# # Half-sized block moves at both ends of the cross-attention pipeline, with the prologue and last group reordered

A Trainium2 kernel in raw Bass, reviewed for correctness before it was run.

## The reference

~~~python
import numpy as np
import jax
import jax.numpy as jnp
def _softmax(x, axis=-1):
    return jax.nn.softmax(x, axis=axis)
def _gelu(x):
    return jax.nn.gelu(x, approximate=True)
def _silu(x):
    return jax.nn.silu(x)
def _sigmoid(x):
    return jax.nn.sigmoid(x)
def _layernorm(x, axis=-1, eps=1e-05):
    m = jnp.mean(x, axis=axis, keepdims=True)
    v = jnp.var(x, axis=axis, keepdims=True)
    return (x - m) / jnp.sqrt(v + eps)
def _scatter_add(tgt, idx, src, axis=0):
    return tgt.at[idx].add(src)
def _segment_sum(src, seg, n):
    return jax.ops.segment_sum(src, seg, n)
kernel_name = 'mk_perceiver_d1_seqx_r8_eabc8b'
def setup_inputs(seed: int=0):
    np.random.seed(seed)
    _w = jnp.asarray
    def _rec_inputs():
        import jax
        import jax.numpy as jnp
        _rk = jax.random.key(seed)
        x = -0.0003929 + 0.9999 * jax.random.normal(jax.random.fold_in(_rk, 1), (2, 128, 256), jnp.float32)
        _lenS = 128 - jax.random.randint(jax.random.fold_in(_rk, 7), (2,), 0, max(1, 128 // 4) + 1, jnp.int32)
        _lenS2 = 2048 - jax.random.randint(jax.random.fold_in(_rk, 8), (2,), 0, max(1, 2048 // 4) + 1, jnp.int32)
        _ctx_1024P = jax.random.normal(jax.random.fold_in(_rk, 11), (2, 16, 128), jnp.float32)
        _ctx_1024c = jax.random.dirichlet(jax.random.fold_in(_rk, 511), 0.3 * jnp.ones((16,), jnp.float32), (2, 2048))
        _ctx_1024t = jnp.einsum('bsk,bkd->bsd', _ctx_1024c, _ctx_1024P)
        _ctx_1024t = _ctx_1024t * jax.lax.rsqrt(jnp.mean(jnp.square(_ctx_1024t)) + 1e-12) * 0.953939
        ctx_1024 = -0.000494167 + 1.00018 * (_ctx_1024t + 0.3 * jax.random.normal(jax.random.fold_in(_rk, 611), (2, 2048, 128), jnp.float32))
        _validS = jnp.arange(128)[None, :] < _lenS[:, None]
        _validS2 = jnp.arange(2048)[None, :] < _lenS2[:, None]
        _causal = jnp.tril(jnp.ones((128, 128), dtype=bool))
        mask_BxS2_bf1 = jnp.ones((2, 2048), dtype=bool)
        return (x, ctx_1024, mask_BxS2_bf1)
    x, ctx_1024, mask_BxS2_bf1 = _rec_inputs()
    def _L0_xattn_setup():
        import jax, jax.numpy as jnp
        import numpy as np
        N_HEADS = 16
        N_KV_HEADS = 8
        HEAD_DIM = 128
        D_TEXT = 256
        D_VISION = 128
        GROUPS = N_HEADS // N_KV_HEADS
        key = jax.random.key(seed)
        ks = jax.random.split(key, 6)
        B, T_text, T_vis = (4, 256, 72)
        text_hidden = jax.random.normal(ks[0], (B, T_text, D_TEXT), dtype=jnp.float32)
        vision_tokens = jax.random.normal(ks[1], (B, T_vis, D_VISION), dtype=jnp.float32)
        vision_mask = jnp.ones((B, T_vis), dtype=bool)
        s = 0.02
        Wq = jax.random.normal(ks[2], (D_TEXT, N_HEADS * HEAD_DIM), dtype=jnp.float32) * s
        Wk = jax.random.normal(ks[3], (D_VISION, N_KV_HEADS * HEAD_DIM), dtype=jnp.float32) * s
        Wv = jax.random.normal(ks[4], (D_VISION, N_KV_HEADS * HEAD_DIM), dtype=jnp.float32) * s
        Wo = jax.random.normal(ks[5], (N_HEADS * HEAD_DIM, D_TEXT), dtype=jnp.float32) * s
        return {'text_hidden': text_hidden, 'vision_tokens': vision_tokens, 'vision_mask': vision_mask, 'Wq': Wq, 'Wk': Wk, 'Wv': Wv, 'Wo': Wo}
    _L0_xattn_all = _L0_xattn_setup()
    _L0_xattn_in = {k: v for k, v in _L0_xattn_all.items() if k in ('Wq', 'Wk', 'Wv', 'Wo')}
    del _L0_xattn_all
    def _L0_attn_setup():
        import jax, jax.numpy as jnp
        import numpy as np
        B, SQ, HIDDEN = (2, 256, 256)
        HEADS, GROUPS, KVC = (16, 4, 128)
        HPG = HEADS // GROUPS
        LAYER_INDEX = 1
        SCALE = KVC ** (-0.5)
        key = jax.random.key(seed)
        k1, k2, k3, k4 = jax.random.split(key, 4)
        return {'x': jax.random.normal(k1, (B, SQ, HIDDEN), jnp.float32), 'w_q': jax.random.normal(k2, (HIDDEN, HEADS * KVC), jnp.float32) * 0.02, 'w_kv': jax.random.normal(k3, (HIDDEN, 2 * GROUPS * KVC), jnp.float32) * 0.02, 'w_dense': jax.random.normal(k4, (HEADS * KVC, HIDDEN), jnp.float32) * 0.02}
    _L0_attn_all = _L0_attn_setup()
    _L0_attn_in = {k: v for k, v in _L0_attn_all.items() if k in ('w_q', 'w_kv', 'w_dense')}
    del _L0_attn_all
    def _L0_ffn_setup():
        import jax, jax.numpy as jnp
        import numpy as np
        B, S, H = (1, 128, 256)
        F = 128
        E = 16
        K = 2
        NS = 1
        ROUTE_SCALE = 1.0
        key = jax.random.key(seed)
        ks = jax.random.split(key, 8)
        def w(k, shape, fan_in):
            return jax.random.normal(k, shape, jnp.float32) * fan_in ** (-0.5)
        return {'hidden_states': jax.random.normal(ks[0], (B, S, H), jnp.float32), 'gate_w': w(ks[1], (H, E), H), 'expert_bias': jnp.zeros((E,), jnp.float32), 'shared_gate_w': w(ks[2], (H, F * NS), H), 'shared_up_w': w(ks[3], (H, F * NS), H), 'shared_down_w': w(ks[4], (F * NS, H), F * NS), 'experts_gate_up': w(ks[5], (E, H, 2 * F), H), 'experts_down': w(ks[6], (E, F, H), F)}
    _L0_ffn_all = _L0_ffn_setup()
    _L0_ffn_in = {k: v for k, v in _L0_ffn_all.items() if k in ('gate_w', 'expert_bias', 'shared_gate_w', 'shared_up_w', 'shared_down_w', 'experts_gate_up', 'experts_down')}
    del _L0_ffn_all
    return {'x': x, 'ctx_1024': ctx_1024, 'mask_BxS2_bf1': mask_BxS2_bf1, 'L0_xattn_Wq': _L0_xattn_in['Wq'], 'L0_xattn_Wk': _L0_xattn_in['Wk'], 'L0_xattn_Wv': _L0_xattn_in['Wv'], 'L0_xattn_Wo': _L0_xattn_in['Wo'], 'L0_attn_w_q': _L0_attn_in['w_q'], 'L0_attn_w_kv': _L0_attn_in['w_kv'], 'L0_attn_w_dense': _L0_attn_in['w_dense'], 'L0_ffn_gate_w': _L0_ffn_in['gate_w'], 'L0_ffn_expert_bias': _L0_ffn_in['expert_bias'], 'L0_ffn_shared_gate_w': _L0_ffn_in['shared_gate_w'], 'L0_ffn_shared_up_w': _L0_ffn_in['shared_up_w'], 'L0_ffn_shared_down_w': _L0_ffn_in['shared_down_w'], 'L0_ffn_experts_gate_up': _L0_ffn_in['experts_gate_up'], 'L0_ffn_experts_down': _L0_ffn_in['experts_down']}
def reference(x, ctx_1024, mask_BxS2_bf1, L0_xattn_Wq, L0_xattn_Wk, L0_xattn_Wv, L0_xattn_Wo, L0_attn_w_q, L0_attn_w_kv, L0_attn_w_dense, L0_ffn_gate_w, L0_ffn_expert_bias, L0_ffn_shared_gate_w, L0_ffn_shared_up_w, L0_ffn_shared_down_w, L0_ffn_experts_gate_up, L0_ffn_experts_down):
    import jax
    import jax.numpy as jnp
    def _L0_xattn_ref(text_hidden, vision_tokens, vision_mask, Wq, Wk, Wv, Wo):
        import jax, jax.numpy as jnp
        import numpy as np
        N_HEADS = 16
        N_KV_HEADS = 8
        HEAD_DIM = 128
        D_TEXT = 256
        D_VISION = 128
        GROUPS = N_HEADS // N_KV_HEADS
        B, T_text, _ = text_hidden.shape
        T_vis = vision_tokens.shape[1]
        scale = jnp.float32(np.sqrt(HEAD_DIM))
        q = (text_hidden @ Wq).reshape(B, T_text, N_HEADS, HEAD_DIM).transpose(0, 2, 1, 3)
        k = (vision_tokens @ Wk).reshape(B, T_vis, N_KV_HEADS, HEAD_DIM).transpose(0, 2, 1, 3)
        v = (vision_tokens @ Wv).reshape(B, T_vis, N_KV_HEADS, HEAD_DIM).transpose(0, 2, 1, 3)
        k = jnp.repeat(k, GROUPS, axis=1)
        v = jnp.repeat(v, GROUPS, axis=1)
        scores = jnp.einsum('bhtd,bhsd->bhts', q, k) / scale
        mask = vision_mask[:, None, None, :]
        scores = jnp.where(mask, scores, -jnp.inf)
        attn = jax.nn.softmax(scores, axis=-1)
        attn = jnp.nan_to_num(attn, nan=0.0)
        out = jnp.einsum('bhts,bhsd->bhtd', attn, v)
        out = out.transpose(0, 2, 1, 3).reshape(B, T_text, N_HEADS * HEAD_DIM)
        return out @ Wo
    def _L0_attn_ref(x, w_q, w_kv, w_dense):
        import jax, jax.numpy as jnp
        import numpy as np
        B, SQ, HIDDEN = (2, 256, 256)
        HEADS, GROUPS, KVC = (16, 4, 128)
        HPG = HEADS // GROUPS
        LAYER_INDEX = 1
        SCALE = KVC ** (-0.5)
        b, sq, _ = x.shape
        sk = sq
        q = jnp.einsum('bsh,he->bse', x, w_q).reshape(b, sq, GROUPS, HPG, KVC)
        kv = jnp.einsum('bsh,he->bse', x, w_kv)
        k, v = jnp.split(kv, 2, axis=-1)
        k = k.reshape(b, sk, GROUPS, KVC)
        v = v.reshape(b, sk, GROUPS, KVC)
        scores = jnp.einsum('bqgpd,bkgd->bgqpk', q, k) * (SCALE / LAYER_INDEX)
        scores = scores.astype(jnp.float32) * LAYER_INDEX
        causal = jnp.arange(sq)[:, None] >= jnp.arange(sk)[None, :]
        scores = jnp.where(causal[None, None, :, None, :], scores, -jnp.inf)
        probs = jax.nn.softmax(scores, axis=-1).astype(x.dtype)
        ctx = jnp.einsum('bgqpk,bkgd->bqgpd', probs, v).reshape(b, sq, HEADS * KVC)
        return jnp.einsum('bse,eh->bsh', ctx, w_dense)
    def _L0_ffn_ref(hidden_states, gate_w, expert_bias, shared_gate_w, shared_up_w, shared_down_w, experts_gate_up, experts_down):
        import jax, jax.numpy as jnp
        import numpy as np
        B, S, H = (1, 128, 256)
        F = 128
        E = 16
        K = 2
        NS = 1
        ROUTE_SCALE = 1.0
        b, s, h = hidden_states.shape
        x = hidden_states.reshape(-1, h)
        T = x.shape[0]
        router_logits = (x @ gate_w).astype(jnp.float32)
        scores = jax.nn.sigmoid(router_logits)
        _, selected = jax.lax.top_k(scores + expert_bias[None, :], K)
        top_scores = jnp.take_along_axis(scores, selected, axis=1)
        top_scores = top_scores / (top_scores.sum(-1, keepdims=True) + 1e-20)
        top_scores = top_scores * ROUTE_SCALE
        shared = jax.nn.silu(x @ shared_gate_w) * (x @ shared_up_w) @ shared_down_w
        comb = jnp.zeros((T, E), jnp.float32).at[jnp.arange(T)[:, None], selected].add(top_scores)
        routed = jnp.zeros_like(x)
        for e in range(E):
            gu = x @ experts_gate_up[e]
            g, u = jnp.split(gu, 2, axis=-1)
            routed = routed + comb[:, e:e + 1] * (jax.nn.silu(g) * u @ experts_down[e])
        return (shared + routed).reshape(b, s, h)
    x = x + _L0_xattn_ref(_layernorm(x, axis=-1), ctx_1024, mask_BxS2_bf1, L0_xattn_Wq, L0_xattn_Wk, L0_xattn_Wv, L0_xattn_Wo)
    x = x + _L0_attn_ref(_layernorm(x, axis=-1), L0_attn_w_q, L0_attn_w_kv, L0_attn_w_dense)
    x = x + _L0_ffn_ref(_layernorm(x, axis=-1), L0_ffn_gate_w, L0_ffn_expert_bias, L0_ffn_shared_gate_w, L0_ffn_shared_up_w, L0_ffn_shared_down_w, L0_ffn_experts_gate_up, L0_ffn_experts_down)
    return x
_drawn_inputs = setup_inputs
def setup_inputs(seed=0):
    import zlib
    import numpy as np
    out = dict(_drawn_inputs(seed))
    spreads = {'L0_ffn_expert_bias': (0.0, 0.1)}
    factors = {'L0_xattn_Wq': 3.14, 'L0_xattn_Wk': 3.142}
    for name, (base, spread) in spreads.items():
        noise = np.random.default_rng([zlib.crc32(name.encode()), seed]).standard_normal(out[name].shape)
        drawn = base * np.exp(spread * noise) if base else spread * noise
        out[name] = jnp.asarray(drawn.astype(out[name].dtype))
    for name, factor in factors.items():
        out[name] = (out[name] * factor).astype(out[name].dtype)
    return out
~~~

## The kernel before

This version passed the check below.

Parts that the change does not touch are left out, as marked.

~~~python
from contextlib import ExitStack
import concourse.bass as bass
from concourse import mybir
ALU = mybir.AluOpType
ACT = mybir.ActivationFunctionType
AX = mybir.AxisListType
F32 = mybir.dt.float32
F32R = mybir.dt.float32r
U8 = mybir.dt.uint8
BF16 = mybir.dt.bfloat16
P = 128
NEG = -1e38
FAR = 3e38
EPS = 1e-5
def after(eng, sem, value):
    if not isinstance(value, int) or value > 0:
        eng.wait_ge(sem, value)
def later(g):
    return not isinstance(g, int) or g > 0
def perceiver_layer(nc, x, ctx_tokens, key_mask, xq_w, xk_w, xv_w, xo_w, sq_w, skv_w, sd_w,
                    gate_w, expert_bias, sh_gate_w, sh_up_w, sh_down_w, ex_gu_w, ex_down_w, out):
    B, T, H = x.shape
    _, KEYS, VIS = ctx_tokens.shape
    assert B == 2 and T == P and VIS == P and H == 2 * P
    HB = H // P
    XH = xq_w.shape[1] // P
    G = xk_w.shape[1] // P
    J = XH // G
    NBLK = KEYS // P
    CH = 512
    NCH = KEYS // CH
    SCALE = float(P) ** -0.5
    SH = sq_w.shape[1] // P
    R = skv_w.shape[1] // (2 * P)
    HR = SH // R
    E = gate_w.shape[1]
    F = ex_down_w.shape[1]
    RING = 4
    assert J == 2 and NCH == 4 and HR == 4 and F == P and E % RING == 0
    QD = 4
    LN = P // QD
    PAIR = 2 * CH
    BEATS = B * J * 2
    NB = G * BEATS
    SLOTS = 4
    ROUTER_STEPS = 20
    LAST = B * G - 1
    assert BEATS == 8 and KEYS == 2 * PAIR and NBLK == 16
    NOKEY = -SCALE * NEG / 2
# ... lines 50 to 60 left out
    with ExitStack() as stack:
        def sb(name, shape, dt=F32):
            return stack.enter_context(nc.sbuf_tensor(name, shape, dt))
        def sem(name):
            return stack.enter_context(nc.semaphore(name))
# ... lines 66 to 81 left out
        with nc.sbuf_tensor("first_pT", [P, J, NBLK, P], F32) as first:
# ... lines 83 to 156 left out
        pair = [stack.enter_context(nc.psum_tensor(f"pair{i}", [P, PAIR], F32)) for i in range(2)]
        rest_banks = [stack.enter_context(nc.psum_tensor(f"bank{i}", [P, CH], F32)) for i in range(4, 8)]
        bank = [pair[i // 2][:, i % 2 * CH:(i % 2 + 1) * CH] for i in range(4)] + [v[:] for v in rest_banks]
        X_BANK = bank[0:2]
        O_BANK = [bank[4][:, p * J * T:(p + 1) * J * T] for p in range(B)]
        O_FINAL = bank[3][:, 0:J * T]
        YO_BANK, WQK_BANK, Q_BANK = bank[5], bank[6], bank[7]
        D_LAST = (bank[7], bank[1])
        TURN2_LAST = (bank[0], bank[2])
        CTX_BANK = [bank[i] for i in (2, 3, 4, 5, 4, 5, 4, 5)]
        TURN_BANK = [bank[i] for i in (7, 6, 0, 1, 7, 6, 0, 1)]
        FIRST_BANK = [bank[i] for i in (7, 6, 4, 5, 7, 6, 5, 4)]
# ... lines 169 to 172 left out
        def hi_block(c, i):
            return pT_hi[:, c].rearrange("p (q j k t) -> p k j q t", q=QD, j=J, k=4)[:, i]
        def lo_block(p, blk):
            return pT[p].rearrange("p q j k t -> p k j q t")[:, blk]
        def turned_block(f, s):
            return (ctxT_hi, ctxT_lo)[s][:, f // 4, f % 4 * CH:(f % 4 + 1) * CH]
        GU, DWN, D_END = bank[0:2], (bank[3], bank[4], bank[5], bank[7]), (bank[2], bank[6])
# ... lines 180 to 183 left out
        consts = sem("consts")
        mask_ready = sem("mask_ready")
        ln_stat, ln_pow, xn_ready = sem("ln_stat"), sem("ln_pow"), sem("xn_ready")
        xnT_psum, xnT_hi_ready, xnT_ready = sem("xnT_psum"), sem("xnT_hi_ready"), sem("xnT_ready")
        xnT_whole = sem("xnT_whole")
        wq_hi_ready, wq_ready = sem("wq_hi_ready"), sem("wq_ready")
        ctxT_psum, ctxT_hi_ready, ctxT_lo_ready = sem("ctxT_psum"), sem("ctxT_hi_ready"), sem("ctxT_lo_ready")
        ctx_hi_ready, ctx_lo_ready = sem("ctx_hi_ready"), sem("ctx_lo_ready")
        wv_hi_ready, wv_ready, wo_hi_ready, wo_ready = (
            sem("wv_hi_ready"), sem("wv_ready"), sem("wo_hi_ready"), sem("wo_ready"))
        wkT_psum, wkT_hi_ready, wkT_ready = sem("wkT_psum"), sem("wkT_hi_ready"), sem("wkT_ready")
        q_psum, q_hi_ready, q_ready = sem("q_psum"), sem("q_hi_ready"), sem("q_ready")
        qk_psum, qk_hi_ready, qk_lo_ready = sem("qk_psum"), sem("qk_hi_ready"), sem("qk_lo_ready")
        scores, masked, exps, turned = sem("scores"), sem("masked"), sem("exps"), sem("turned")
        landed = [sem(f"landed{b}") for b in range(B)]
        pT_hi_ready, pT_lo_ready = sem("pT_hi_ready"), sem("pT_lo_ready")
        final_psum, final_hi_ready, final_lo_ready = sem("final_psum"), sem("final_hi_ready"), sem("final_lo_ready")
        odd_lo_ready = sem("odd_lo_ready")
        vo_psum, vT_ready, vo_hi_ready, vo_ready = sem("vo_psum"), sem("vT_ready"), sem("vo_hi_ready"), sem("vo_ready")
        av, final_av = sem("av"), sem("final_av")
        rden_step, some_key_ready = sem("rden_step"), sem("some_key_ready")
        first_psum, first_ready = sem("first_psum"), sem("first_ready")
        q0_psum = [sem(f"q0_psum{b}") for b in range(B)]
        q0_ready = [sem(f"q0_ready{b}") for b in range(B)]
        wkT0_psum, wkT0_ready, qk0_psum = sem("wkT0_psum"), sem("wkT0_ready"), sem("qk0_psum")
        oT_hi_ready, oT_ready, y_psum, yT_hi_ready, yT_ready, out_psum, added = (
            sem("oT_hi_ready"), sem("oT_ready"), sem("y_psum"), sem("yT_hi_ready"), sem("yT_ready"),
            sem("out_psum"), sem("added"))
        ld_wq2, ld_wkv2, ld_wd2 = [sem(f"ld_wq2_{i}") for i in range(2)], sem("ld_wkv2"), sem("ld_wd2")
        ld_wd2_last, wd2_last_hi_ready = sem("ld_wd2_last"), sem("wd2_last_hi_ready")
        wq2_hi_ready, wk2_hi_ready, wd2_hi_ready = sem("wq2_hi_ready"), sem("wk2_hi_ready"), sem("wd2_hi_ready")
# ... lines 215 to 223 left out
            sem("p2T_psum"), sem("p2T_ready"), sem("c2_psum"), sem("c2_hi_ready"), sem("c2_ready"),
            sem("d2_psum"), sem("added2"))
        ld_gate = sem("ld_gate")
        ld_gu = [sem(f"ld_gu{i}") for i in range(RING)]
        ld_dn = [sem(f"ld_dn{i}") for i in range(RING)]
        gu_hi_ready, gu_ready = sem("gu_hi_ready"), sem("gu_ready")
        dn_hi_ready, dn_ready, h_hi_ready, h_lo_ready = (
            sem("dn_hi_ready"), sem("dn_ready"), sem("h_hi_ready"), sem("h_lo_ready"))
        logits, gate_exp, route_step = sem("logits"), sem("gate_exp"), sem("route_step")
        gu_psum, silu_ready, h_ready, down_psum, added3 = (
            sem("gu_psum"), sem("silu_ready"), sem("h_ready"), sem("down_psum"), sem("added3"))
        stored = sem("stored")
        def move(eng, p, a, q):
            eng.dma_start(pT[p][LN * q:LN * (q + 1), a].bitcast(F32),
                          blocks[p][LN * a:LN * (a + 1), q]).then_inc(landed[p], 16)
        block = stack.enter_context(nc.Block())
        @block.sync
        def _(sp):
            sp.dma_start(resid[:], x_v).then_inc(ld_x, 16)
            def load_wq(g):
                if isinstance(g, int) and g == 1:
                    sp.wait_ge(q0_psum[0], 1)
                elif not isinstance(g, int) or g:
                    sp.wait_ge(wq_ready, g - 1)
                sp.dma_start(wq[:], xq_v[g]).then_inc(ld_wq, 16)
            def load_wk(g):
                if isinstance(g, int) and g == 1:
                    sp.wait_ge(wkT0_psum, 1)
                elif not isinstance(g, int) or g:
                    sp.wait_ge(wkT_psum, g - 1)
                sp.dma_start(wk[:], xk_v[g]).then_inc(ld_wk, 16)
            def load_o(g):
                after(sp, wo_ready, g)
                sp.dma_start(wv[:], xv_v[g]).then_inc(ld_wv, 16)
                sp.dma_start(wo[:], xo_v[g]).then_inc(ld_wo, 16)
# ... lines 259 to 261 left out
            def load_ctx(c):
                p, k = divmod(c, NCH)
                sp.dma_start(ctx_raw[:, c * CH:(c + 1) * CH],
                             ctx_v[1 - p, :, k * CH:(k + 1) * CH]).then_inc(ld_ctx[c], 16)
            load_wq(0)
            load_wk(0)
            for c in range(NCH):
                load_ctx(c)
            load_mask(0)
            for c in range(NCH, B * NCH):
                load_ctx(c)
            load_mask(1)
            load_wq(1)
            load_wk(1)
            load_o(0)
            sp.dma_start(gatew[:], gate_w.rearrange("(k p) e -> p k e", p=P)).then_inc(ld_gate, 16)
            sp.dma_start(bias_b[:, 0, :], expert_bias.rearrange("(a e) -> a e", a=1).broadcast_to([P, E])
                         ).then_inc(ld_gate, 16)
            def move_blocks(g, p):
                after(sp, av, 4 * (2 * g + p - 1))
                sp.wait_ge(turned, 2 * (2 * g + p) + 2)
                for r in range(QD):
                    for q in range(QD):
                        move(sp, p, q, (q + r) % QD)
            load_wq(2)
            load_wk(2)
            load_wq(3)
            with sp.Fori(1, G - 3) as g:
                move_blocks(g - 1, 1)
                load_wk(g + 2)
                move_blocks(g, 0)
                load_wq(g + 3)
                load_o(g)
            for g in range(G - 3, G):
                move_blocks(g - 1, 1)
                if g + 2 < G:
                    load_wk(g + 2)
                if g == G - 1:
                    load_o(g)
                move_blocks(g, 0)
                if g != G - 1:
                    load_o(g)
            def load_q(r):
                after(sp, wq2_ready, r - 1)
                sp.dma_start(wq2_of[r % 2][0].rearrange("p (k e) -> p k e", k=HB), sq_v[r]).then_inc(ld_wq2[r % 2], 16)
            def load_kv(r):
                after(sp, wv2_ready, r)
                after(sp, wk2_ready, r)
                for i in range(2):
                    sp.dma_start(wkv2.rearrange("p (k s e) -> p k s e", k=HB, s=2)[:, :, i, :],
                                 skv_v[r, i]).then_inc(ld_wkv2, 16)
            def load_d(r):
                if isinstance(r, int) and r == R - 1:
                    sp.wait_ge(wq2_ready, R - 1)
                    dst, done = wq2, ld_wd2_last
                else:
                    after(sp, wd2_ready, r)
                    dst, done = wd2, ld_wd2
                sp.dma_start(dst.rearrange("p (h n) -> p h n", h=HR), sd_v[r]).then_inc(done, 16)
            sp.wait_ge(landed[1], 256 * (G - 1))
            load_q(0)
            load_kv(0)
            load_d(0)
            sp.wait_ge(landed[0], 256 * (G - 1))
            load_q(1)
            sp.dma_start(ring_gu[:, 0, :, 0:F], sh_gate_w.rearrange("(k p) f -> p k f", p=P)).then_inc(ld_gu[0], 16)
# ... lines 328 to 353 left out
        def _(pool):
# ... lines 355 to 366 left out
            def power(b, n):
                pool.wait_ge(ln_stat, 3 * (B * n + (b if n else 1 - b) + 1))
                pool.tensor_tensor(rstd[:, b], var_eps[:, b], minus_half[:], ALU.pow).then_inc(ln_pow, 1)
            def rest(dst, src, hi, ready):
                pool.tensor_tensor(dst, src, hi.bitcast(F32), ALU.subtract).then_inc(ready, 1)
            def rest_wq(g):
                pool.wait_ge(wq_hi_ready, g)
                rest(wq_lo[:], wq[:], wq_hi[:], wq_ready)
# ... lines 375 to 391 left out
            def ctx_rest(b):
                pool.wait_ge(ctx_hi_ready, NCH * (b + 1))
                rest(ctx_lo[:, b].rearrange("p i d -> p (i d)"), ctx_raw[:, b * KEYS:(b + 1) * KEYS],
                     ctx_hi[:, b].rearrange("p i d -> p (i d)"), ctx_lo_ready)
            def mask(b):
                pool.wait_ge(ld_mask[b], 16)
                for k in range(NCH):
                    pool.tensor_scalar(mask_bias[:, b, k * CH:(k + 1) * CH].rearrange("p (i q) -> p i q", q=P),
                                       mask8[:, b].rearrange("p (q i) -> p i q", i=NBLK)[:, 4 * k:4 * k + 4, :],
                                       -1.0, -NEG, ALU.add, ALU.mult).then_inc(mask_ready, 1)
            power(1, 0)
            power(0, 0)
            mask(0)
            pool.wait_ge(xnT_hi_ready, B)
            pool.tensor_tensor(xnT_lo[:].rearrange("p k t -> p (k t)"), xnT[:].rearrange("p k t -> p (k t)"),
                               xnT_hi[:].rearrange("p k t -> p (k t)").bitcast(F32),
                               ALU.subtract).then_inc(xnT_ready, B)
            rest_wq(1)
            mask(1)
            ctx_rest(0)
            rest_wq(2)
            ctx_rest(1)
            rest_o(0)
            rest_wq(3)
            for c in range(4):
                rest_p(1, 1, c)
            with pool.Fori(2, G - 2) as g:
                beats(g, True)
            for g in range(G - 2, G):
                beats(g, False)
            for c in (0, 2):
                rest_p(LAST - 1, 0, c)
            def split_q(r):
                pool.wait_ge(wq2_hi_ready, r + 1)
                raw, hi, lo = wq2_of[r % 2]
                rest(lo, raw, hi, wq2_ready)
            def split_k(r):
                pool.wait_ge(wk2_hi_ready, r + 1)
                rest(wk2_lo, wk2, wk2_hi, wk2_ready)
            def split_d(r):
                if isinstance(r, int) and r == R - 1:
                    pool.wait_ge(wd2_last_hi_ready, 1)
                    rest(wq2_lo, wq2, wq2_hi, wd2_ready)
                else:
                    pool.wait_ge(wd2_hi_ready, r + 1)
                    rest(wd2_lo, wd2, wd2_hi, wd2_ready)
# ... lines 438 to 484 left out
        def _(pe):
# ... lines 486 to 498 left out
            def xn_transpose(b, n, dst):
                pe.wait_ge(xn_ready, B * n + (b if n else 1 - b) + 1)
                for k in range(HB):
                    last = pe.transpose(dst[:, k * P:(k + 1) * P], xn[:, b, k * P:(k + 1) * P], ident[:])
                last.then_inc(xnT_psum, 1)
            def wk_transpose(g):
                pe.wait_ge(ld_wk, 16 * (g + 1))
                after(pe, qk_lo_ready, 2 * g)
                pe.transpose(WQK_BANK[:, 0:P], wk[:], ident[:]).then_inc(wkT_psum if later(g) else wkT0_psum, 1)
            def q_project(g, j):
                if j == 0:
# ... lines 510 to 518 left out
            def q_fold(g):
                pe.wait_ge(wkT_ready, g)
                pe.wait_ge(q_ready, g)
                product(WQK_BANK[:], (wkT_hi[:], wkT_lo[:]), (qT_hi[:], qT_lo[:]), True, True).then_inc(qk_psum, 1)
            def score(g, m):
                p, j, h = m // 4, m // 2 % 2, m % 2
                if m % 4 == 0:
# ... lines 526 to 533 left out
                last.then_inc(scores, 1)
            def attend(u, p, c):
                pe.wait_ge(pT_lo_ready, 4 * (u - 1) + c + 1)
                dst = O_BANK[p].rearrange("p (j q t) -> p j q t", j=J, q=QD)
                for i in range(4):
                    blk = 4 * c + i
                    last = product(dst, (ctx_hi[:, p, blk], ctx_lo[:, p, blk]),
                                   (hi_block(c, i), lo_block(p, blk)), blk == 0, blk == NBLK - 1)
                last.then_inc(av, 1)
            def attend_blocks(first, end):
                dst = O_BANK[0].rearrange("p (j q t) -> p j q t", j=J, q=QD)
                for blk in range(first, end):
# ... lines 546 to 552 left out
                    if i == 3:
                        last.then_inc(av, 1)
            def y_project(n, g):
                pe.wait_ge(wv_ready, g + 1)
                pe.wait_ge(oT_ready, n + 1)
                after(pe, added, 2 * n)
                product(YO_BANK[:, 0:J * T], (wv_hi[:], wv_lo[:]), (oT_hi[:], oT_lo[:]),
                        True, True).then_inc(y_psum, 1)
            def out_project(n, g):
                pe.wait_ge(wo_ready, g + 1)
                pe.wait_ge(yT_ready, n + 1)
# ... lines 564 to 623 left out
            def q0_fold(b):
# ... lines 625 to 627 left out
                pe.matmul(WQK_BANK[:, cols], wkT0, q0[:, cols], start=True, stop=True
                          ).then_inc(qk_psum if b == 0 else qk0_psum, 1)
            def score_half(m, i):
                dst = bank[2 * (m % 2) + i]
# ... lines 632 to 634 left out
            def turn_first(f):
# ... lines 636 to 643 left out
                for i in range(4):
                    cols = slice((4 * c + i) * P, (4 * c + i + 1) * P)
                    last = pe.transpose(FIRST_BANK[f][:, i * P:(i + 1) * P], probs[:, j, cols], ident[:])
                last.then_inc(turned if c == 3 else first_psum, 1)
            def attend_first(first, end):
                pe.wait_ge(first_ready, 2 * J * 2)
                dst = O_BANK[0].rearrange("p (j t) -> p j t", j=J)
                for blk in range(first, end):
                    last = pe.matmul(dst, ctx_raw[:, blk * P:(blk + 1) * P], first_pT[:, :, blk, :],
                                     start=(blk == 0), stop=(blk == NBLK - 1))
                    if blk % 4 == 3:
                        last.then_inc(av, 1)
            pe.matmul(Q_BANK[:], ones[:, 0:P], ones[:], start=True, stop=True)
            busy(3)
# ... lines 658 to 690 left out
            pe.wait_ge(ctxT_lo_ready, 2 * NCH)
            score(0, 5)
            turn_first(4)
            turn_first(5)
            score(0, 6)
            turn_first(6)
            turn_first(7)
            pe.wait_ge(first_ready, 5)
            q_project(1, 0)
            q_project(1, 1)
            pe.wait_ge(first_ready, 6)
            wk_transpose(1)
            score(0, 7)
            q_fold(1)
            attend_first(0, 4)
            score(1, 0)
            score(1, 1)
            attend_first(4, 10)
            score(1, 2)
            attend_first(10, 12)
            score(1, 3)
            attend_first(12, 16)
            score(1, 4)
            y_project(0, 0)
            score(1, 5)
            q_project(2, 0)
            q_project(2, 1)
            wk_transpose(2)
            score(1, 6)
            out_project(0, 0)
            q_fold(2)
            score(1, 7)
            pe.wait_ge(ctx_lo_ready, B)
            attend(1, 1, 0)
            attend(1, 1, 1)
            with pe.Fori(2, G - 1) as g:
                for m in range(BEATS):
                    beat(g, m, True, True, True)
            def turn_final(f):
                j, c = f // 4, f % 4
                pe.wait_ge(exps, 4 * (G - 1) + 2 + j + 1)
                if f in (2, 3):
                    pe.wait_ge(masked, NB - 1)
                if f >= 4:
                    pe.wait_ge(final_lo_ready, f - 3)
                for i in range(4):
                    cols = slice((4 * c + i) * P, (4 * c + i + 1) * P)
                    last = pe.transpose(TURN_BANK[f][:, i * P:(i + 1) * P], probs[:, j, cols], ident[:])
                last.then_inc(final_psum, 1)
            def attend_final(c):
                pe.wait_ge(final_lo_ready, 4 + c + 1)
                dst = O_FINAL.rearrange("p (j t) -> p j t", j=J)
                for i in range(4):
                    blk = 4 * c + i
                    last = product(dst, (ctx_hi[:, 1, blk], ctx_lo[:, 1, blk]),
                                   (ctxT_hi[:, :, blk * P:(blk + 1) * P], ctxT_lo[:, :, blk * P:(blk + 1) * P]),
                                   blk == 0, blk == NBLK - 1)
                last.then_inc(final_av, 1)
            for m in range(BEATS - 1):
                beat(G - 1, m, False, True, True)
            score(G - 1, BEATS - 1)
            for f in range(4):
                turn_final(f)
# ... lines 754 to 756 left out
            QA, QB, KV, D_BANK = bank[0], bank[1], bank[2], bank[7]
            SC, PC = bank[3:5], bank[5:7]
            XT = [(xnT_hi[:, k, :], xnT_lo[:, k, :]) for k in range(HB)]
            def keep_warm(where, count):
                for _ in range(count):
                    pe.matmul(where, pT_hi[:, 0, 0:P], pT_hi[:, 0, 0:CH], start=True, stop=True)
            def query(r, head, cols, done):
                dst, h = (QA, QB)[head // 2], head % 2
                _, hi, lo = wq2_of[r % 2]
# ... lines 766 to 770 left out
                if h == 1:
                    last.then_inc(done, 1)
            def first_query(head, cols):
                dst, (_, hi, lo) = QA[:, cols], wq2_of[0]
# ... lines 775 to 781 left out
            def queries2(r, cols):
                pe.wait_ge(wq2_ready, r + 1)
                for head in range(HR):
                    query(r, head, cols, (qa_psum, qb_psum)[head // 2])
            def keys_values2(r, cols, done):
                pe.wait_ge(wk2_ready, r + 1)
                pe.wait_ge(wv2_ready, r + 1)
# ... lines 789 to 794 left out
                for b in range(cols.start // T, cols.stop // T):
                    for k in range(HB):
                        last = pe.matmul(KV[:, (B + b) * P:(B + b + 1) * P], xnT[:, k, b * T:(b + 1) * T],
                                         wv2[:, k], start=(k == 0), stop=(k == HB - 1))
                last.then_inc(done, 1)
            def scores2(r, b):
                for h in range(HR):
                    if h == HR // 2:
                        pe.wait_ge(qb_ready if r or b else first_qb_ready, r + 1)
                    mm = pe.matmul(SC[b][:, h * P:(h + 1) * P], q2T[:, h, b * T:(b + 1) * T],
                                   k2T[:, b * T:(b + 1) * T], start=True, stop=True)
# ... lines 806 to 960 left out
        def _(act):
# ... lines 962 to 976 left out
            def xnT_copy_whole(b, n, rows):
                act.wait_ge(xnT_ready, B * n + b + 1)
                act.activation(xnT[:, :, b * T:(b + 1) * T], rows, ACT.Copy).then_inc(xnT_whole, 1)
            def wkT_copy(g):
                act.wait_ge(wkT_psum, g)
                act.activation(wkT_hi[:], WQK_BANK[:, 0:P], ACT.Copy).then_inc(wkT_hi_ready, 1)
            def q_copy(g):
                act.wait_ge(q_psum, g)
                act.activation(qT_hi[:], Q_BANK[:], ACT.Copy).then_inc(q_hi_ready, 1)
            def fold_copy(g, p):
                if p == 0 and not later(g):
                    act.wait_ge(qk0_psum, 1)
                elif p == 0 or not later(g):
                    act.wait_ge(qk_psum, g + 1)
                if p == 1:
                    act.wait_ge(qk_lo_ready, 2 * g + 1)
                b = 1 - p
                after(act, scores, BEATS * (g - 1) + 4 * (p + 1))
                act.activation(qk_hi[:, p].rearrange("p j t -> p (j t)"), WQK_BANK[:, b * J * T:(b + 1) * J * T],
                               ACT.Copy).then_inc(qk_hi_ready, 1)
            def wq_round(g):
                after(act, q_psum, g - 1)
                act.wait_ge(ld_wq, 16 * (g + 1))
                act.activation(wq_hi[:], wq[:], ACT.Copy).then_inc(wq_hi_ready, 1)
            def o_round(g):
                after(act, out_psum, 2 * g)
                act.wait_ge(ld_wv, 16 * (g + 1))
                act.activation(wv_hi[:], wv[:], ACT.Copy).then_inc(wv_hi_ready, 1)
                act.wait_ge(ld_wo, 16 * (g + 1))
                act.activation(wo_hi[:], wo[:], ACT.Copy).then_inc(wo_hi_ready, 1)
            def exp_row(g, row):
                p, j = row // J, row % J
                act.wait_ge(masked, BEATS * g + 2 * row + 2)
                act.activation(probs[:, j], probs[:, j], ACT.Exp, bias=lowest[:, p, j, 1:2], scale=-1.0,
                               accum_out=den[:, p, j:j + 1]).then_inc(exps, 1)
            def p_round(g, p, c):
                u = 2 * g + p
                if c == 0:
                    act.wait_ge(landed[p], 256 * (g + p))
                after(act, av, 4 * (u - 1) + c + 1 if not isinstance(u, int) or u else 0)
                act.activation(hi_slot(c), chunk(p, c).bitcast(F32), ACT.Copy).then_inc(pT_hi_ready, 1)
            def oT_copy(n, src, p, done, count):
                if isinstance(n, int):
                    act.wait_ge(some_key_ready, p + 1)
                act.wait_ge(done, count)
                act.activation(oT_hi[:], src, ACT.Copy, scale=some_key[:, p]).then_inc(oT_hi_ready, 1)
            def yT_copy(n):
                act.wait_ge(y_psum, n + 1)
                act.activation(yT_hi[:], YO_BANK[:, 0:J * T], ACT.Copy).then_inc(yT_hi_ready, 1)
            def oT_unit(u, p):
                oT_copy(u, O_BANK[p], p, av, 4 * (u + 1))
            def group(g, wq_on, fold_on, out_on, last=False):
                fold_copy(g, 1)
                p_round(g - 1, 0, 0)
                p_round(g - 1, 0, 1)
                if out_on:
                    oT_unit(2 * (g - 2) + 1, 1)
                p_round(g - 1, 0, 2)
                exp_row(g, 0)
                if out_on:
                    yT_copy(2 * (g - 2) + 1)
                if fold_on:
                    q_copy(g + 1)
                    wkT_copy(g + 1)
                p_round(g - 1, 0, 3)
                if wq_on:
                    wq_round(g + 2)
                exp_row(g, 1)
                o_round(g - 1)
                if last:
                    oT_unit(2 * (g - 1), 0)
                p_round(g - 1, 1, 0)
                p_round(g - 1, 1, 1)
                if not last:
                    oT_unit(2 * (g - 1), 0)
                p_round(g - 1, 1, 2)
                if fold_on:
                    fold_copy(g + 1, 0)
                yT_copy(2 * (g - 1))
                exp_row(g, 2)
                p_round(g - 1, 1, 3)
                if not last:
                    exp_row(g, 3)
            def final_hi(f):
                act.wait_ge(final_psum, f + 1)
                act.activation(turned_block(f, 0), TURN_BANK[f], ACT.Copy).then_inc(final_hi_ready, 1)
            def copy_first(f):
                j, c = f // 4, f % 4
                if c == 3:
                    act.wait_ge(turned, j + 1)
                else:
                    act.wait_ge(first_psum, 3 * j + c + 1)
                act.activation(first_pT[:, j, 4 * c:4 * c + 4].rearrange("p k t -> p (k t)"),
# ... lines 1070 to 1093 left out
            fold_copy(0, 1)
            ctx_round(1)
            ctx_chunk(5)
            wq_round(1)
            exp_row(0, 0)
            ctx_chunk(6)
            ctx_chunk(7)
            exp_row(0, 1)
            for f in range(4):
                copy_first(f)
            ctx_round(2)
            copy_first(4)
            copy_first(5)
            ctx_round(3)
            exp_row(0, 2)
            copy_first(6)
            copy_first(7)
            q_copy(1)
            wkT_copy(1)
            wq_round(2)
            ctx_round(NCH)
            ctx_round(NCH + 1)
            fold_copy(1, 0)
            exp_row(0, 3)
            fold_copy(1, 1)
            ctx_round(NCH + 2)
            ctx_round(NCH + 3)
            o_round(0)
            exp_row(1, 0)
            exp_row(1, 1)
            oT_unit(0, 0)
            wq_round(3)
            yT_copy(0)
            p_round(0, 1, 0)
            q_copy(2)
            wkT_copy(2)
            p_round(0, 1, 1)
            exp_row(1, 2)
            fold_copy(2, 0)
            p_round(0, 1, 2)
            p_round(0, 1, 3)
            exp_row(1, 3)
            with act.Fori(2, G - 2) as g:
                group(g, True, True, True)
            group(G - 2, False, True, True)
            group(G - 1, False, False, True, last=True)
            final_hi(0)
            final_hi(1)
            exp_row(G - 1, 3)
            for f in range(2, 8):
                final_hi(f)
            act.wait_ge(vo_psum, 1)
            act.activation(wk[:], bank[2][:, 0:P], ACT.Copy).then_inc(vT_ready, 1)
            p_round(G - 1, 0, 0)
            oT_unit(LAST - 2, 1)
            p_round(G - 1, 0, 1)
            yT_copy(LAST - 2)
            act.wait_ge(vo_psum, 2)
            act.activation(wq_hi[:].rearrange("p k e -> p (k e)"), bank[2][:], ACT.Copy).then_inc(vo_hi_ready, 1)
            p_round(G - 1, 0, 2)
            p_round(G - 1, 0, 3)
            act.wait_ge(ld_wq2[0], 16)
            act.wait_ge(final_av, 2)
# ... lines 1157 to 1165 left out
            QA, KV, PC = bank[0], bank[2], bank[5:7]
# ... lines 1167 to 1184 left out
            def group2(r, before, behind):
# ... lines 1186 to 1193 left out
                if r == 1:
                    for s in range(RING):
                        act.wait_ge(ld_gu[s], 32 if s == 0 else 16)
                        act.activation(gu_hi[:, s], ring_gu[:, s].rearrange("p k f -> p (k f)"),
                                       ACT.Copy).then_inc(gu_hi_ready, 1)
# ... lines 1199 to 1216 left out
            act.wait_ge(first_q, 1)
            act.activation(q2T[:, 0:2, 0:T], q_half(slice(0, T)), ACT.Copy).then_inc(first_qk_ready, 1)
            act.wait_ge(first_kv, 1)
            act.activation(k2T[:, 0:T], KV[:, 0:T], ACT.Copy).then_inc(first_qk_ready, 1)
            xnT_rows = xnT_copy(1, 1, WQK_BANK)
            xnT_copy_whole(1, 1, xnT_rows)
            act.wait_ge(qa_psum, 1)
            act.activation(q2T[:, 0:2, T:2 * T], q_half(slice(T, 2 * T)), ACT.Copy).then_inc(qa_ready, 1)
            exps2(0, 0)
            act.wait_ge(kv2_psum, 1)
# ... lines 1227 to 1270 left out
        def _(dve):
# ... lines 1272 to 1278 left out
            def norm_apply(b, n):
                dve.wait_ge(ln_pow, B * n + (b if n else 1 - b) + 1)
                after(dve, xnT_psum, B * (n - 1) + b + 1)
                dve.tensor_scalar(xn[:, b, :], resid[:, b, :], meanvar[:, b, 0:1], rstd[:, b],
# ... lines 1283 to 1299 left out
            def rest_of(lo, src, hi, hi_ready, count, ready):
                dve.wait_ge(hi_ready, count + 1)
                dve.tensor_tensor(lo[:], src[:, 0:lo.shape[1]], hi[:].bitcast(F32), ALU.subtract).then_inc(ready, 1)
            def wkT_rest(g):
                rest_of(wkT_lo, WQK_BANK, wkT_hi, wkT_hi_ready, g - 1, wkT_ready)
            def q_rest(g):
                rest_of(qT_lo, Q_BANK, qT_hi, q_hi_ready, g - 1, q_ready)
            def denominators(u, p):
# ... lines 1308 to 1314 left out
            def mask_pair(g, m):
                def count(v):
                    return v if isinstance(v, int) else dve.to_reg(v)
                M = BEATS * g + m
# ... lines 1319 to 1332 left out
            def turn(g, row):
# ... lines 1334 to 1337 left out
                dve.transpose(blocks[p][:, :, j].rearrange("p q k t -> p k q t"),
                              probs[:, j].rearrange("p (k q t) -> p k q t", q=QD, t=LN)).then_inc(turned, 1)
            def oT_rest(n, src, p):
                dve.wait_ge(oT_hi_ready, n + 1)
# ... lines 1342 to 1395 left out
            QB, KV, D_BANK = bank[1], bank[2], bank[7]
            SC, PC = bank[3:5], bank[5:7]
            def first_qb(b, done, count, ready):
                cols = slice(b * T, (b + 1) * T)
                dve.wait_ge(done, count)
                dve.tensor_copy(q2T[:, 2:4, cols],
                                QB[:].rearrange("p (h t) -> p h t", h=2)[:, :, cols]).then_inc(ready, 1)
# ... lines 1403 to 1451 left out
            dve.wait_ge(mask_ready, B * NCH)
            mask_pair(0, 5)
            any_key(1)
            mask_pair(0, 6)
            q_rest(1)
            wkT_rest(1)
            mask_pair(0, 7)
            fold_rest(1, 0)
            turn(0, 2)
            turn(0, 3)
            mask_pair(1, 0)
            fold_rest(1, 1)
            denominators(0, 0)
            mask_pair(1, 1)
            mask_pair(1, 2)
            mask_pair(1, 3)
            dve.wait_ge(ctxT_psum, B * NCH)
            dve.wait_ge(ctx_hi_ready, B * NCH)
            dve.wait_ge(ctx_lo_ready, B)
            dve.wait_ge(av, 4)
            turn(1, 0)
            oT_rest(0, O_BANK[0], 0)
            turn(1, 1)
            mask_pair(1, 4)
            yT_rest(0)
            denominators(1, 1)
            mask_pair(1, 5)
            q_rest(2)
            wkT_rest(2)
            mask_pair(1, 6)
            fold_rest(2, 0)
            mask_pair(1, 7)
            turn(1, 2)
            turn(1, 3)
            with dve.Fori(2, G - 1) as g:
                group(g, True, True)
            group(G - 1, False, True, last=True)
            for f in range(2):
                final_lo(f)
            add_out(LAST - 3, LAST - 3, 0)
            denominators(LAST - 1, 0)
            for f in range(2, 8):
                final_lo(f)
            oT_rest(LAST - 2, O_BANK[1], 1)
# ... lines 1496 to 1660 left out
_INS = ['x', 'ctx_1024', 'mask_BxS2_bf1', 'L0_xattn_Wq', 'L0_xattn_Wk', 'L0_xattn_Wv', 'L0_xattn_Wo',
# ... lines 1662 to 1664 left out
_OUTS = [((2, 128, 256), 'float32')]
def kernel(**inputs):
# ... lines 1667 to 1672 left out
    for name in _INS:
        a = _np.ascontiguousarray(inputs[name])
        arrays[f"in_{name}_dram"] = a
        args.append(nc.dram_tensor(f"in_{name}_dram", a.shape, _mybir.dt.from_np(a.dtype), kind="ExternalInput").ap())
    for i, (shape, dtype) in enumerate(_OUTS):
        dt = _mybir.dt.from_np(_np.dtype(dtype))
        args.append(nc.dram_tensor(f"out_{i}_dram", shape, dt, kind="ExternalOutput").ap())
# ... lines 1680 to 1684 left out
~~~

## The change

For the second batch's unit of the first group and of group `G - 2`, the SBUF-to-SBUF move of the transposed probabilities is split into two halves of eight key blocks. The first half signals a new semaphore, `half_landed`, so ScalarE can begin rounding chunks 0 and 1 while the second half is still travelling. The prologue of PE, ACT, DVE and Pool is reordered so that the next group's query work and the first attend chunk run earlier. The last group now uses the same `oT_unit` position as the other groups.

~~~diff
--- before.py
+++ after.py
@@ -195,8 +195,9 @@
         q_psum, q_hi_ready, q_ready = sem("q_psum"), sem("q_hi_ready"), sem("q_ready")
         qk_psum, qk_hi_ready, qk_lo_ready = sem("qk_psum"), sem("qk_hi_ready"), sem("qk_lo_ready")
         scores, masked, exps, turned = sem("scores"), sem("masked"), sem("exps"), sem("turned")
         landed = [sem(f"landed{b}") for b in range(B)]
+        half_landed = sem("half_landed")
         pT_hi_ready, pT_lo_ready = sem("pT_hi_ready"), sem("pT_lo_ready")
         final_psum, final_hi_ready, final_lo_ready = sem("final_psum"), sem("final_hi_ready"), sem("final_lo_ready")
         odd_lo_ready = sem("odd_lo_ready")
         vo_psum, vT_ready, vo_hi_ready, vo_ready = sem("vo_psum"), sem("vT_ready"), sem("vo_hi_ready"), sem("vo_ready")
@@ -235,8 +236,12 @@
         stored = sem("stored")
         def move(eng, p, a, q):
             eng.dma_start(pT[p][LN * q:LN * (q + 1), a].bitcast(F32),
                           blocks[p][LN * a:LN * (a + 1), q]).then_inc(landed[p], 16)
+        def move_half(eng, a, q, half, done):
+            keys = slice(half * NBLK // 2, (half + 1) * NBLK // 2)
+            eng.dma_start(pT[1][LN * q:LN * (q + 1), a, :, keys].bitcast(F32),
+                          blocks[1][LN * a:LN * (a + 1), q, :, keys]).then_inc(done, 16)
         block = stack.enter_context(nc.Block())
         @block.sync
         def _(sp):
             sp.dma_start(resid[:], x_v).then_inc(ld_x, 16)
@@ -282,19 +287,34 @@
                 sp.wait_ge(turned, 2 * (2 * g + p) + 2)
                 for r in range(QD):
                     for q in range(QD):
                         move(sp, p, q, (q + r) % QD)
+            def move_halves(g):
+                after(sp, av, 8 * g)
+                sp.wait_ge(turned, 2 * (2 * g + 1) + 2)
+                for half, done in ((0, half_landed), (1, landed[1])):
+                    for r in range(QD):
+                        for q in range(QD):
+                            move_half(sp, q, (q + r) % QD, half, done)
             load_wq(2)
             load_wk(2)
             load_wq(3)
-            with sp.Fori(1, G - 3) as g:
+            move_halves(0)
+            load_wk(3)
+            move_blocks(1, 0)
+            load_wq(4)
+            load_o(1)
+            with sp.Fori(2, G - 3) as g:
                 move_blocks(g - 1, 1)
                 load_wk(g + 2)
                 move_blocks(g, 0)
                 load_wq(g + 3)
                 load_o(g)
             for g in range(G - 3, G):
-                move_blocks(g - 1, 1)
+                if g == G - 1:
+                    move_halves(g - 1)
+                else:
+                    move_blocks(g - 1, 1)
                 if g + 2 < G:
                     load_wk(g + 2)
                 if g == G - 1:
                     load_o(g)
@@ -411,11 +431,11 @@
             ctx_rest(0)
             rest_wq(2)
             ctx_rest(1)
             rest_o(0)
-            rest_wq(3)
             for c in range(4):
                 rest_p(1, 1, c)
+            rest_wq(3)
             with pool.Fori(2, G - 2) as g:
                 beats(g, True)
             for g in range(G - 2, G):
                 beats(g, False)
@@ -710,20 +730,20 @@
             attend_first(10, 12)
             score(1, 3)
             attend_first(12, 16)
             score(1, 4)
-            y_project(0, 0)
-            score(1, 5)
             q_project(2, 0)
             q_project(2, 1)
             wk_transpose(2)
+            y_project(0, 0)
+            score(1, 5)
+            pe.wait_ge(ctx_lo_ready, B)
+            attend(1, 1, 0)
             score(1, 6)
-            out_project(0, 0)
             q_fold(2)
             score(1, 7)
-            pe.wait_ge(ctx_lo_ready, B)
-            attend(1, 1, 0)
             attend(1, 1, 1)
+            out_project(0, 0)
             with pe.Fori(2, G - 1) as g:
                 for m in range(BEATS):
                     beat(g, m, True, True, True)
             def turn_final(f):
@@ -1010,9 +1030,14 @@
                 act.activation(probs[:, j], probs[:, j], ACT.Exp, bias=lowest[:, p, j, 1:2], scale=-1.0,
                                accum_out=den[:, p, j:j + 1]).then_inc(exps, 1)
             def p_round(g, p, c):
                 u = 2 * g + p
-                if c == 0:
+                if isinstance(g, int) and p == 1 and g in (0, G - 2):
+                    if c == 0:
+                        act.wait_ge(half_landed, 256 if g == 0 else 512)
+                    if c == 2:
+                        act.wait_ge(landed[p], 256 * (g + p))
+                elif c == 0:
                     act.wait_ge(landed[p], 256 * (g + p))
                 after(act, av, 4 * (u - 1) + c + 1 if not isinstance(u, int) or u else 0)
                 act.activation(hi_slot(c), chunk(p, c).bitcast(F32), ACT.Copy).then_inc(pT_hi_ready, 1)
             def oT_copy(n, src, p, done, count):
@@ -1042,14 +1067,11 @@
                 if wq_on:
                     wq_round(g + 2)
                 exp_row(g, 1)
                 o_round(g - 1)
-                if last:
-                    oT_unit(2 * (g - 1), 0)
                 p_round(g - 1, 1, 0)
                 p_round(g - 1, 1, 1)
-                if not last:
-                    oT_unit(2 * (g - 1), 0)
+                oT_unit(2 * (g - 1), 0)
                 p_round(g - 1, 1, 2)
                 if fold_on:
                     fold_copy(g + 1, 0)
                 yT_copy(2 * (g - 1))
@@ -1105,12 +1127,12 @@
             copy_first(4)
             copy_first(5)
             ctx_round(3)
             exp_row(0, 2)
+            q_copy(1)
+            wkT_copy(1)
             copy_first(6)
             copy_first(7)
-            q_copy(1)
-            wkT_copy(1)
             wq_round(2)
             ctx_round(NCH)
             ctx_round(NCH + 1)
             fold_copy(1, 0)
@@ -1121,17 +1143,17 @@
             o_round(0)
             exp_row(1, 0)
             exp_row(1, 1)
             oT_unit(0, 0)
-            wq_round(3)
-            yT_copy(0)
             p_round(0, 1, 0)
             q_copy(2)
             wkT_copy(2)
+            yT_copy(0)
             p_round(0, 1, 1)
+            wq_round(3)
+            p_round(0, 1, 2)
             exp_row(1, 2)
             fold_copy(2, 0)
-            p_round(0, 1, 2)
             p_round(0, 1, 3)
             exp_row(1, 3)
             with act.Fori(2, G - 2) as g:
                 group(g, True, True, True)
@@ -1472,13 +1494,13 @@
             turn(1, 0)
             oT_rest(0, O_BANK[0], 0)
             turn(1, 1)
             mask_pair(1, 4)
+            q_rest(2)
+            wkT_rest(2)
+            mask_pair(1, 5)
             yT_rest(0)
             denominators(1, 1)
-            mask_pair(1, 5)
-            q_rest(2)
-            wkT_rest(2)
             mask_pair(1, 6)
             fold_rest(2, 0)
             mask_pair(1, 7)
             turn(1, 2)
~~~

## The check

The check is the build for the chip, then a run in the instruction-level simulator with its race detector on. The run must end, and the outputs must be finite and agree with the reference within bounds. The ways it can end:

A. it passes
B. a data race: two accesses to the same memory (SBUF, PSUM or DRAM) that nothing orders, a PSUM bank conflict among them
C. a semaphore race: a wait that different increments can meet, or an increment or clear that is not ordered with a wait and can change what the wait sees
D. deadlock or hang: instructions wait on each other for ever, whether the build finds the cycle, the simulator stops, or the run times out
E. NaN or inf turns up in an output or on the way
F. wrong values: finite, but they differ from the reference by more than the check allows
G. a read of memory that was never written or still holds another tile's data, or an access out of bounds
H. the build refuses the kernel: no space, an operand or instruction that the hardware rules do not allow, or a check of the builder such as low-precision accumulation
I. the chip stops the program with an error

## The review, before the run

G = 8, so SP peels g = 1, loops over 2..4 and unrolls 5..7. Several helper bodies (`turn`, `rest_p`, `beats`, `beat`, the SBUF layout) are not shown.

**Counts: safe.**
- Each `move_halves` issues 16 DMAs per half, so it adds 256 to `half_landed` and 256 to `landed[1]`.
- `p_round(0, 1, ·)` waits for 256 on `half_landed`, then 256 on `landed[1]` at c = 2. `p_round(6, 1, ·)` waits for 512 and 1792.
- In `act.Fori` g is not an int, so units 1..4 keep the old wait. Unit 5 is int 5, outside `(0, G - 2)`.
- `landed[1]` still totals 7·256 = 1792.
- The second batch on `half_landed` is issued only after `turned` ≥ 28, far behind the first wait.

**Half geometry: safe.** The key slices are 0:8 and 8:16, and chunk c holds blocks 4c..4c+3. Chunks 0 and 1 therefore need half 0 only. Pool may rewrite them in place while half 1 lands on disjoint bytes.

**Peeled SP trip: safe.** `load_wk(3)`, `load_wq(4)` and `load_o(1)` compute the same waits as the register form (2, 3, 1).

**Prologue order: no cycle found.**
- Of `first_ready`, `q_copy(1)` and `wkT_copy(1)` need no more than 5 and 6, from `copy_first(4)` and `(5)`, which ACT still runs earlier.
- `q_project(2)` follows `q_fold(1)`. `wk_transpose(2)` waits for `qk_lo_ready` ≥ 4.
- `y_project(0, 0)` waits for `oT_ready` and still precedes `attend(1, 1, 0)`. Bank 4 is therefore not written while `oT_rest(0)` reads it.
- `rest_wq(3)` behind `rest_p(1, 1, 3)` directly delays only the waits of `load_wq(4)` and `q_project(3)`. Neither feeds the rounding.

**Last group: no cycle found.** `p_round(6, 1, 0)` and `(6, 1, 1)` need `av` ≥ 49 and 50, below the 52 that `oT_unit(12, 0)` needs.

**Reuse of `blocks[1]`: the weak area.** `landed[1]` had two meanings: `pT[1]` is filled, and every read of `blocks[1]` is finished. In the two split units only the moves of keys 8..15 now signal it.

- *First split.* `turn(1, 2)` overwrites `blocks[1]`. It must wait for `exp_row(1, 2)`, which follows `p_round(0, 1, 0)` and its `half_landed` wait on ACT. The order holds through `exps`.
- *Second split.* SP runs `move_halves(6)`, `load_o(7)` and `move_blocks(7, 0)`, then `sp.wait_ge(landed[1], 256 * (G - 1))`, then `load_q(0)`, `load_kv(0)`, `load_d(0)`. That wait makes sense only if the weight buffers reuse the memory of `blocks[1]`.
- Sizes support the reuse. `load_q(1)` and the expert rings, behind the matching `landed[0]` wait, come to 4 + 8 + 4 = 16 KiB, exactly one `blocks` buffer.
- A 4 KiB load spans several 2 KiB (q, j) rows, each containing both halves, so it touches bytes that half 0 reads.

SP never waits for `half_landed`. Its other waits are `wo_ready` ≥ 7, `av` ≥ 52 and `turned` ≥ 30. They come from `o_round(6)`, unit 12's attends and `exp_row(7, 1)`. ACT runs `o_round(6)` and `exp_row(7, 1)` before the `half_landed` ≥ 512 wait, and unit 12 needs nothing from it. A hidden order could cover half 0's reads: Pool doing `rest_o(6)` after `rest_p(13, 1, 0)`, or DVE doing `oT_rest(12)` before `turn(7, 1)`.

Sharing SP's queue alone is not a dependable order. The Trainium skill's page "DMA: Bandwidth & Descriptors" says completion is not FIFO per issuing engine and tells the author to use the completion semaphore. The kernel agrees: `ld_ctx[c]`, `ld_mask[b]` and `ld_wq2[i]` each have their own semaphore on this one queue. On silicon the overlap is unlikely in time, but a happens-before detector would report the weight load's write against the first-half move's read. A wait for `half_landed` ≥ 512 beside the `landed[1]` wait would close it.

**Numerics, shapes, build.** The arithmetic is unchanged. The half moves have a regular [32, 2, 8, 32] pattern and a same-size bitcast, as `chunk(p, c).bitcast(F32)` already has.

Least trust: the `landed[1]` wait in front of `load_q(0)`.

Chances: A 0.31, B 0.57, C 0.04, D 0.04, E 0.005, F 0.015, G 0.01, H 0.005, I 0.005.

Forecast: B.

## The result

The version failed with a data race.

~~~text
RaceCondition: Single-core race (core 0)
WRITE(den) without proper synchronization with prior op READ(den) which is DVE instruction #62, but this WRITE is only synchronized with DVE instructions through #60.
Prior Instruction I-3268 : DVE Reciprocal wait:S[exps]>=4 out=[dt.float32@rden_set+2:[[4, 128], [1, 2]]] in=[dt.float32@den_set+2:[[4, 128], [1, 2]]]  update:S[rden_step]++1
Current Instruction I-2582 : ACT Activation wait:S[masked]>=14 out=[dt.float32@probs_set:[[4096, 128], [1, 2048]], dt.float32@den_set+2:[[4, 128], [1, 1]]] in=[dt.float32@probs_set:[[4096, 128], [1, 2048]], dt.float32@lowest_set+5:[[8, 128], [1, 1]], -1, 0] func=ActivationFunctionType.Exp  update:S[exps]++1
~~~

## The repair

A later version passed the same check. Against the failing version:

~~~diff
--- before.py
+++ after.py
@@ -1491,21 +1491,21 @@
             dve.wait_ge(ctx_hi_ready, B * NCH)
             dve.wait_ge(ctx_lo_ready, B)
             dve.wait_ge(av, 4)
             turn(1, 0)
             oT_rest(0, O_BANK[0], 0)
             turn(1, 1)
             mask_pair(1, 4)
             q_rest(2)
             wkT_rest(2)
+            denominators(1, 1)
             mask_pair(1, 5)
             yT_rest(0)
-            denominators(1, 1)
             mask_pair(1, 6)
             fold_rest(2, 0)
             mask_pair(1, 7)
             turn(1, 2)
             turn(1, 3)
             with dve.Fori(2, G - 1) as g:
                 group(g, True, True)
             group(G - 1, False, True, last=True)
             for f in range(2):
~~~

## Why

The fault is in the reordered DVE prologue. Before the change the order was `mask_pair(1, 4)`, `yT_rest(0)`, `denominators(1, 1)`, `mask_pair(1, 5)`. After it, the order is `mask_pair(1, 4)`, `q_rest(2)`, `wkT_rest(2)`, `mask_pair(1, 5)`, `yT_rest(0)`, `denominators(1, 1)`.

The two instructions in the message can be counted out. `exp_row` waits with `act.wait_ge(masked, BEATS * g + 2 * row + 2)`. With `BEATS` = 8, a wait of 14 is g = 1, row = 2, so p = 1 and j = 0. That is `exp_row(1, 2)`. It writes its row sum through `accum_out=den[:, p, j:j + 1]`, which is element offset 2 of `den`, the `den_set+2` of the message.

The Reciprocal reads two elements from the same offset, `den[:, 1, 0:2]`, and waits for `exps` >= 4. The fourth exponential is `exp_row(0, 3)`, so this is `denominators(1, 1)`: it inverts the sums of group 0 for p = 1. The body of `denominators` is left out, but the message shows the read.

So `den[:, 1, 0]` is used again by group 1, and group 0's reader must be done first. No semaphore states that directly: the only update on the Reciprocal is `rden_step`, and the wait printed on the Exp is `masked`. The order came from position. The fourteenth `masked` increment belongs to pair 8·1 + 5 = 13 counted from zero, which is `mask_pair(1, 5)`. While `denominators(1, 1)` stood in front of it on DVE, waiting for 14 also covered the Reciprocal.

With the new order the fourteenth increment fires before the Reciprocal. The message says the write is ordered after DVE only through #60, while the read is #62. That fits `mask_pair(1, 5)` ending at #60, `yT_rest(0)` as #61 and the Reciprocal as #62. The bodies that would confirm #60 and #61 are left out.

No other wait ahead of `exp_row(1, 2)` on ACT closes the gap. `yT_copy(0)` comes earlier, but it is what releases `yT_rest(0)`; it says nothing about what DVE does afterwards.

Only j = 0 is exposed. `exp_row(1, 3)` writes j = 1 and waits for `masked` >= 16, which is `mask_pair(1, 7)`, still behind `denominators(1, 1)` in the failing version.

The repair is one move: `denominators(1, 1)` goes back in front of `mask_pair(1, 5)`, behind `wkT_rest(2)`. Waiting for 14 again covers the Reciprocal, so the order is restored on the machine and the check is not merely silenced. `yT_rest(0)` stays behind `mask_pair(1, 5)`, so its new place was not the fault. The earlier `q_rest(2)` and `wkT_rest(2)` also stay.

The half moves, `half_landed`, the peeled SP trip and the PE, ACT and Pool reorderings are all kept in the version that passed. None of them needed changing to pass. The evidence does not settle whether the weight loads reuse bytes of `blocks[1]`, or what orders them if they do.

## On a chip

Nothing on a chip orders the two either: the Trainium skill's "The Big Picture" page says the engines run in parallel and synchronise only through semaphores. If ACT's new row sum landed before the Reciprocal read it, one head of group 0 would be normalised by group 1's sum, finite but wrong. Only the short `yT_rest(0)` stands between on DVE while the Exp runs over 2048 elements, so the order may usually come out right by timing; no run on a chip is shown.

## The review in hindsight

The letter was right and the cause was wrong. The forecast rested on the `landed[1]` wait in front of `load_q(0)`, with the claim that a detector "would report the weight load's write against the first-half move's read". The version that passed keeps those lines and adds no `half_landed` wait on SP, so that place was not a race for this check.

The step that missed the fault is "**Prologue order: no cycle found.**" Its bullets test the reordering for deadlock, with one overwrite check, bank 4 against `oT_rest(0)`. It did not ask which orders between engines the other moved instructions had carried, and it mentions neither the moved DVE calls nor `den`.

The body of `denominators` and most of `mask_pair` are left out, but their names, `M = BEATS * g + m` and the other pieces were in view. `exp_row` writes `accum_out=den[:, p, j:j + 1]`, its wait gives 14 for `exp_row(1, 2)`, and the diff moves `denominators(1, 1)` from in front of `mask_pair(1, 5)`, the fourteenth increment, to behind it. Asking what each moved DVE call had been ordered before would have led there.

## What to carry to other kernels

When an instruction moves past one that increments a semaphore, list every wait that this increment satisfies and ask what the moved instruction touches that the waiter overwrites. An order may rest only on a reader standing in front of another instruction's increment, as `denominators(1, 1)` did with `mask_pair(1, 5)`. Small side outputs such as `accum_out` are buffers too, and a reordering needs a check for lost write-after-read orders as well as for cycles.
